# A change to a kernel

A Trainium2 kernel in raw Bass. Each change is traced through the code before it is run; then its result is given, and at the end why.

## The inputs

From the reference program:

~~~python
kernel_name = 'mk_seq_preln_d1_jaxref_r8_4fbdae'
_drawn_inputs = setup_inputs
def setup_inputs(seed: int=0):
    np.random.seed(seed)
    _w = jnp.asarray
    def _L0_attn_setup():
        import jax, jax.numpy as jnp
        import numpy as np
        DIM = 128
        NHEAD = 16
        HEAD_DIM = DIM // NHEAD
        def _rotate_half(t):
            h = t.shape[-1] // 2
            return jnp.concatenate([-t[..., h:], t[..., :h]], axis=-1)
        key = jax.random.key(seed)
        ks = jax.random.split(key, 5)
        B, N = (4, 256)
        return {'x': jax.random.normal(ks[0], (B, N, DIM), dtype=jnp.float32), 'qkv_w': jax.random.normal(ks[1], (3 * DIM, DIM), dtype=jnp.float32) * 0.02, 'qkv_b': jax.random.normal(ks[2], (3 * DIM,), dtype=jnp.float32) * 0.02, 'proj_w': jax.random.normal(ks[3], (DIM, DIM), dtype=jnp.float32) * 0.02, 'proj_b': jax.random.normal(ks[4], (DIM,), dtype=jnp.float32) * 0.02}
    _L0_attn_in = _L0_attn_setup()
    def _L0_ffn_setup():
        import jax, jax.numpy as jnp
        import numpy as np
        B, S, H, E = (2, 1024, 128, 8)
        SCALE = 0.5
        key = jax.random.key(seed)
        k1, k2 = jax.random.split(key)
        x = jax.random.normal(k1, (B, S, H), dtype=jnp.float32)
        gate_w = jax.random.normal(k2, (E, H), dtype=jnp.float32) * 0.02
        coeff = SCALE * (1.0 + 0.05 * jnp.arange(E, dtype=jnp.float32))
        expert_w = coeff[:, None, None] * jnp.eye(H, dtype=jnp.float32)
        return {'x': x, 'gate_w': gate_w, 'expert_w': expert_w}
    _L0_ffn_in = _L0_ffn_setup()
    _d = {'L0_attn_x': _L0_attn_in['x'], 'L0_attn_qkv_w': _L0_attn_in['qkv_w'], 'L0_attn_qkv_b': _L0_attn_in['qkv_b'], 'L0_attn_proj_w': _L0_attn_in['proj_w'], 'L0_attn_proj_b': _L0_attn_in['proj_b'], 'L0_ffn_gate_w': _L0_ffn_in['gate_w'], 'L0_ffn_expert_w': _L0_ffn_in['expert_w']}
    _x0 = _d['L0_attn_x']
    _d['L0_attn_x'] = jax.random.normal(jax.random.fold_in(jax.random.key(seed), 1), (4, 1024, 128), dtype=_x0.dtype)
    del _x0
    return _d
def setup_inputs(seed=0):
    import zlib
    import numpy as np
    out = dict(_drawn_inputs(seed))
    spreads = {}
    factors = {'L0_attn_qkv_w': 8.0, 'L0_attn_qkv_b': 8.0, 'L0_attn_proj_w': 8.0, 'L0_attn_proj_b': 2.721}
    for name, (base, spread) in spreads.items():
        noise = np.random.default_rng([zlib.crc32(name.encode()), seed]).standard_normal(out[name].shape)
        drawn = base * np.exp(spread * noise) if base else spread * noise
        out[name] = jnp.asarray(drawn.astype(out[name].dtype))
    for name, factor in factors.items():
        out[name] = (out[name] * factor).astype(out[name].dtype)
    return out
~~~

## The kernel

This version passes the check below. Parts that the changes do not touch are left out, as marked.

~~~python
import concourse.bass as bass
from concourse import mybir
from contextlib import ExitStack
P = 128
B, N, D = 4, 1024, 128
H, HD = 16, 8
E = 8
TILES = B * N // P
TPB = N // P
HALF = 512
UT = HALF // P
HEADS = B * H
SCALE = float(HD) ** -0.5
EPS = 1e-5
OR = HD + 1
CG = 32
# ... lines 17 to 24 stand in the diff
QH = 4
# ... lines 26 to 39 stand in the diff
    with ctx:
        def sb(name, shape, dt=f32):
            return ctx.enter_context(nc.sbuf_tensor(name, shape, dt))
        def pb(name, shape, dt=f32):
            return ctx.enter_context(nc.psum_tensor(name, shape, dt))
        def sem(name):
            return ctx.enter_context(nc.semaphore(name))
        x_sb = sb("x_sb", [P, TILES, D])
        v_all = sb("v_all", [P, TILES, D])
        ident_rot = sb("ident_rot", [P, 2, P])
        ident = ident_rot[:, 0, :]
        ident_bf = sb("ident_bf", [P, P], bf16)
        cos_t = sb("cos_t", [P, N])
        sin_t = sb("sin_t", [P, N])
# ... lines 54 to 61 left out
        gw_nat = sb("gw_nat", [E, D])
        gw_t = sb("gw_t", [P, E])
        ew_nat = sb("ew_nat", [P, E, D])
        ew_t = sb("ew_t", [P, E, D])
        rank = sb("rank", [P, UT, E])
# ... lines 67 to 71 left out
        rstd = sb("rstd", [P, TILES])
        xn = sb("xn", [P, 2, UT, D])
        xn_t = sb("xn_t", [P, 2, HALF])
        rc = sb("rc", [P, 2, 2, HALF])
# ... lines 76 to 94 stand in the diff
        a_t = rope
        x1 = res1[:, :, :].rearrange("p g (t d) -> p g t d", d=D)
        z = xn
        z_t = xn_t
        x1z = sb("x1z", [P, 2, UT, D])
# ... lines 100 to 108 left out
        y_all = prob[:, 0:4, :, :].rearrange("p s a (b d) -> p (s a b) d", d=D)
        sel = prob[:, 4:6, :, :].rearrange("p s a (b d) -> p s (a b) d", d=D)
        sel2 = prob[:, 6:8, :, :].rearrange("p g a (b c d) -> p g (a b) c d", c=2, d=D)
        ps_nat = [pb(f"ps_nat{i}", [P, HALF]) for i in range(2)]
        ps_s = [pb(f"ps_s{i}", [P, 2 * HALF]) for i in range(2)]
# ... lines 114 to 120 stand in the diff
        s_bn, s_mv, s_std, s_rstd = sem("bn_stats"), sem("mean_var"), sem("std"), sem("rstd")
        s_xn, s_xt_ps, s_xt_sb = sem("xn_made"), sem("xn_t_in_psum"), sem("xn_t_in_sbuf")
# ... lines 123 to 133 stand in the diff
        t_at = [sem("attn_staged_even"), sem("attn_staged_odd")]
        t_an, t_y_ps = sem("attn_normalised"), sem("proj_in_psum")
        t_x1, t_bn, t_mv, t_std, t_rstd, t_z = sem("x1_made"), sem("t_bn_stats"), sem("t_mean_var"), sem("t_std"), sem("t_rstd"), sem("z_made")
        t_zt_ps, t_zt_sb, t_g_ps = sem("z_t_in_psum"), sem("z_t_in_sbuf"), sem("gate_in_psum")
# ... lines 138 to 144 stand in the diff
        def at(t, off, base, it):
            q, u = divmod(t - off, STEPS)
            if isinstance(base, int) and not 0 <= base + q < QUADS:
                return None, 0, 0, 0
            return base + q, q % 2, it + q // 2, u
        def turns(eng, turn, peel=1):
            turn(0, 0, 2 * peel * STEPS)
            with eng.Fori(peel, QUADS // 2) as it:
                turn(it * 2, it, 2 * STEPS)
            turn(QUADS, QUADS // 2, T_DEN + 1)
        def sums_at(rows, g):
            return rows.rearrange("c (j n) -> c j n", j=H)[:, bass.ds((g % (H // QH)) * QH, QH), bass.ds((g // (H // QH)) * BLOCK, BLOCK)]
        def need(eng, semaphore, count):
# ... lines 158 to 163 stand in the diff
                unit(n, n % 2, 2)
            with eng.Fori(peel, UNITS // 2 - 1) as it:
                for g in range(2):
                    unit(it * 2 + g, g, 2)
            unit(UNITS - 2, 0, 1)
            unit(UNITS - 1, 1, 0)
        @block.sync
        def _(sp):
            sp.dma_start(x_sb[:, 0:TPB, :], x[0].rearrange("(t p) d -> p t d", p=P)).then_inc(s_x0, 16)
            sp.dma_start(x_sb[:, TPB:TILES, :], x[1:B].rearrange("b (t p) d -> p (b t) d", p=P)).then_inc(s_x, 16)
            sp.dma_start(w_nat[:, :, :], qkv_w.rearrange("(c p) d -> p c d", p=P)).then_inc(s_wqkv, 16)
            sp.dma_start(b_cols[:, :], qkv_b[0:2 * D].rearrange("(c p) -> p c", p=P), allow_slow_non_contiguous=True).then_inc(s_wqkv, 16)
            sp.dma_start(ident_rot[:, :, :], ident_rot_c).then_inc(s_wqkv, 16)
            sp.dma_start(pw_nat[:, :], proj_w).then_inc(s_wtail, 16)
            sp.dma_start(gw_nat[:, :], gate_w).then_inc(s_wtail, 16)
            sp.dma_start(ew_nat[:, :, :], expert_w.rearrange("e f h -> f e h")).then_inc(s_wtail, 16)
            sp.dma_start(cos_t[:, :], cos_c).then_inc(s_const, 16)
            sp.dma_start(sin_t[:, :], sin_c).then_inc(s_const, 16)
# ... lines 182 to 187 stand in the diff
                        if s == 0:
                            sp.wait_ge(s_hi, f * 2 + qk + 1)
                        elif s == 1:
# ... lines 191 to 264 stand in the diff
                tok = bass.ds(n * HALF, HALF)
                sp.dma_start(a_raw[:, g, :], heads_t[:, 0:HD, tok]).then_inc(t_at[g], 16)
                sp.dma_start(a_rden[:, g, :], rden_t[:, tok].rearrange("c (a n) -> c a n", a=1).broadcast_to((GROUPS_C, HD, HALF))).then_inc(t_at[g], 16)
# ... lines 268 to 276 stand in the diff
            def store(n, g, ahead):
                if ahead == 2:
                    sp.wait_ge(t_an, n + 1)
                    stage(n + 2, g)
                sp.wait_ge(t_out, n + 1)
                sp.dma_start(out_t[:, bass.ds(n * UT, UT), :], y_all[:, bass.ds(n * UT, UT), :]).then_inc(s_out, 16)
            units(sp, store)
            sp.wait_ge(s_out, 16 * UNITS)
        @block.gpsimd
        def _(pool):
            nc.gpsimd.memset(eps_c[:, :], EPS).then_inc(s_eps, 1)
# ... lines 288 to 298 stand in the diff
                for qk in range(2):
                    pool.wait_ge(s_rc, f * 2 + qk + 1 + 2)
                    nc.gpsimd.tensor_tensor(rope[:, qk, :], rc[:, qk, 0, :], rc[:, qk, 1, :], ALU.add).then_inc(s_rope, 1)
                for qk in range(2):
                    pool.wait_ge(s_hi, f * 2 + qk + 1)
                    nc.gpsimd.tensor_tensor(res1[:, qk, :], rope[:, qk, :], split_sb[:, qk, 0, :], ALU.subtract).then_inc(s_res, 1)
                for qk in range(2):
                    pool.wait_ge(s_mid, f * 2 + qk + 1)
# ... lines 307 to 312 stand in the diff
                                      .rearrange("p t (j d) -> p t j d", d=HD)).then_inc(s_vr, 1)
# ... lines 314 to 337 stand in the diff
            def combine(n, g, ahead):
                pool.wait_ge(t_z, n + 1)
                need(pool, t_out, n - 1)
                nc.gpsimd.tensor_tensor(x1z[:, g, :, :], x1[:, g, :, :], z[:, g, :, :], ALU.add).then_inc(t_x1z, 1)
# ... lines 342 to 354 left out
        def _(act):
            act.wait_ge(s_ewt_ps, 1)
            nc.scalar.activation(ew_t[:, :, :].rearrange("p e d -> p (e d)"), ps_s[0][:, :], ACT.Copy).then_inc(s_ewt_sb, 1)
# ... lines 358 to 361 left out
            def xt_copy(f, g):
                act.wait_ge(s_xt_ps, f + 1)
                nc.scalar.activation(xn_t[:, g, :], ps_m[:, :], ACT.Copy).then_inc(s_xt_sb, 1)
            def high_middle(f, g, ahead):
                for qk in range(2):
                    act.wait_ge(s_rope, f * 2 + qk + 1 + 2)
                    act.wait_ge(s_parts[qk], 16 * SPLITS * (f + 1))
                    nc.scalar.activation(split_sb[:, qk, 0, :], rope[:, qk, :], ACT.Copy).then_inc(s_hi, 1)
                if ahead:
                    xt_copy(f + 1, 1 - g)
                for qk in range(2):
                    act.wait_ge(s_res, f * 2 + qk + 1)
                    nc.scalar.activation(split_sb[:, qk, 1, :], res1[:, qk, :], ACT.Copy).then_inc(s_mid, 1)
            xt_copy(0, 0)
            units(act, high_middle)
            def turn(base, it, steps):
                for t in range(steps):
                    g, par, k, u = at(t, S_OFF, base, it)
                    if g is not None:
                        if u % LUMP == 0:
                            need(act, s_pv, g * (STEPS // LUMP) + u // LUMP - SLOTS // LUMP + 1)
                        act.wait_ge(s_sc, g * STEPS + u + 1)
                        nc.scalar.activation(prob[:, u % SLOTS, :, :].rearrange("p a q -> p (a q)"), ps_s[u % 2][:, :], ACT.Exp, scale=SCALE).then_inc(s_exp, 1)
# ... lines 385 to 398 stand in the diff
                nc.scalar.activation(stdt[:, g, :], mvt[:, g, :, 1], ACT.Sqrt, bias=eps_c[:, :]).then_inc(t_std, 1)
            def z_copy(n, g):
                act.wait_ge(t_zt_ps, n + 1)
                nc.scalar.activation(z_t[:, g, :], ps_m[:, :], ACT.Copy).then_inc(t_zt_sb, 1)
            def select(n, g, t):
                act.wait_ge(t_e_ps, n * UT + t + 1)
                act.wait_ge(t_oh, n + 1)
                need(act, t_s2, n * UT + t - 1)
                for e in range(EV, E):
                    ins = nc.scalar.activation(sel[:, t % 2, e, :], ps_s[t % 2][:, e * D:(e + 1) * D], ACT.Copy, scale=onehot[:, g, t, e:e + 1])
                ins.then_inc(t_selA, 1)
# ... lines 410 to 418 left out
            root(0, 0)
            z_copy(0, 0)
            units(act, tail_unit, 1)
        @block.vector
# ... lines 423 to 433 stand in the diff
            nc.vector.tensor_copy(b_qk[:, :, :].rearrange("p a b -> p (a b)"), ps_nat[1][:, P:P + 4]).then_inc(s_wt_sb, 1)
            dve.wait_ge(s_pgt_ps, 1)
            nc.vector.tensor_copy(pw_t[:, :], ps_nat[1][:, 2 * P:3 * P])
            nc.vector.tensor_copy(gw_t[:, :], ps_nat[1][:, 3 * P:3 * P + E]).then_inc(s_pgt_sb, 1)
            for c, (first, end) in enumerate(STATS):
                dve.wait_ge((s_x0, s_x)[c], 16)
                with dve.Fori(first // UT, end // UT) as it:
                    for t in range(UT):
                        nc.vector.bn_stats(bn6[:, bass.ds(it * UT + t, 1), :].rearrange("p a s -> p (a s)"), x_sb[:, bass.ds(it * UT + t, 1), :].rearrange("p a d -> p (a d)")).then_inc(s_bn, 1)
# ... lines 443 to 449 left out
            dve.wait_ge(s_const, 48)
            def normalise(f, g):
                for t in range(UT):
                    c = f * UT + t
                    ins = nc.vector.tensor_scalar(xn[:, g, t, :], x_sb[:, bass.ds(c, 1), :].rearrange("p a d -> p (a d)"),
                                                  mv[:, bass.ds(c, 1), 0:1].rearrange("p a s -> p (a s)"), rstd[:, bass.ds(c, 1)], ALU.subtract, ALU.mult)
                ins.then_inc(s_xn, 1)
            def rotate(f, g, ahead):
                if ahead:
                    normalise(f + 1, 1 - g)
                for qk in range(2):
                    n = f * 2 + qk
                    dve.wait_ge(s_qk_ps, n + 1)
                    dve.wait_ge(s_rope, n + 1)
                    for a, table in ((0, cos_t), (1, sin_t)):
                        to = rc[:, qk, a, :] if qk else rc[:, qk, a, :].rearrange("p (c r) -> p r c", r=HALF_R)
                        src, tab = ps_s[qk][:, a * HALF:(a + 1) * HALF], table[:, g * HALF:(g + 1) * HALF]
                        if not qk:
                            src, tab = src.rearrange("p (r c) -> p r c", r=HALF_R), tab.rearrange("p (r c) -> p r c", r=HALF_R)
                        ins = nc.vector.scalar_tensor_tensor(to, src, b_qk[:, a, qk:qk + 1], tab, ALU.add, ALU.mult)
                    ins.then_inc(s_rc, 1)
                dve.wait_ge(s_v_ps, f + 1)
                nc.vector.tensor_tensor(v_all[:, bass.ds(f * UT, UT), :], ps_o[:, :].rearrange("p (t d) -> p t d", t=UT),
# ... lines 473 to 478 stand in the diff
                nc.vector.reciprocal(rden[:, par, :], den[:, par, :]).then_inc(s_rd, 1)
            def turn(base, it, steps):
                for t in range(steps):
                    g, par, k, u = at(t, 0, base, it)
                    if g is not None:
                        if u == 0:
                            need(dve, s_neg, g - 1)
# ... lines 486 to 496 stand in the diff
            turns(dve, turn, 2)
            def residual(n, g):
                dve.wait_ge(t_y_ps, n + 1)
                nc.vector.tensor_tensor(x1[:, g, :, :], ps_o[:, :].rearrange("p (t d) -> p t d", t=UT), x_sb[:, bass.ds(n * UT, UT), :], ALU.add).then_inc(t_x1, 1)
# ... lines 501 to 507 left out
            def second_norm(n, g):
# ... lines 509 to 511 left out
                for t in range(UT):
                    ins = nc.vector.tensor_scalar(z[:, g, t, :], x1[:, g, t, :], mvt[:, g, t, 0:1], rstdt[:, g, t:t + 1], ALU.subtract, ALU.mult)
                ins.then_inc(t_z, 1)
            def choose(n, g):
# ... lines 516 to 518 left out
                nc.vector.tensor_reduce(best[:, g, :], gate, AX.X, ALU.max).then_inc(t_best, 1)
                dve.wait_ge(t_best, n + 1)
                nc.vector.tensor_tensor(hit[:, g, :, :], gate, best[:, g, :].rearrange("p (t a) -> p t a", a=1).broadcast_to(over), ALU.is_equal).then_inc(t_hit, 1)
                dve.wait_ge(t_hit, n + 1)
                nc.vector.tensor_tensor(rnk[:, g, :, :], hit[:, g, :, :], rank[:, :, :], ALU.mult).then_inc(t_rnk, 1)
                dve.wait_ge(t_rnk, n + 1)
                nc.vector.tensor_reduce(brnk[:, g, :], rnk[:, g, :, :], AX.X, ALU.max).then_inc(t_brnk, 1)
                dve.wait_ge(t_brnk, n + 1)
                nc.vector.tensor_tensor(onehot[:, g, :, :], rnk[:, g, :, :], brnk[:, g, :].rearrange("p (t a) -> p t a", a=1).broadcast_to(over), ALU.is_equal).then_inc(t_oh, 1)
            def select(n, g, t):
# ... lines 529 to 531 left out
                nc.vector.tensor_tensor(sel[:, t % 2, 0:EV, :], ps_s[t % 2][:, 0:EV * D].rearrange("p (e d) -> p e d", d=D),
                                        onehot[:, g, t, 0:EV].rearrange("p (e a) -> p e a", a=1).broadcast_to((P, EV, D)), ALU.mult).then_inc(t_selV, 1)
            def finish(n, g):
# ... lines 535 to 538 left out
                nc.vector.tensor_tensor(y_all[:, bass.ds(n * UT, UT), :], sel2[:, g, :, 0, :], x1z[:, g, :, :], ALU.add).then_inc(t_out, 1)
            def tail_unit(n, g, ahead):
                select(n, g, 0)
                if not isinstance(n, int) or n > 0:
# ... lines 543 to 545 left out
                select(n, g, 1)
                if ahead:
                    second_norm(n + 1, 1 - g)
                select(n, g, 2)
# ... lines 550 to 556 stand in the diff
            choose(0, 0)
            invert(QUADS - 1, 1)
            units(dve, tail_unit, 1)
            finish(UNITS - 1, 1)
        @block.tensor
        def _(pe):
            mm = nc.tensor.matmul
            pe.wait_ge(s_wqkv, 48)
            id_rot = ident_rot[:, :, :].rearrange("p a f -> p (a f)")
            for qk in range(2):
                mm(ps_nat[0][:, qk * 2 * P:(qk + 1) * 2 * P], w_nat[:, qk, :], id_rot, start=True, stop=True)
            mm(ps_nat[1][:, 0:P], w_nat[:, 2, :], ident, start=True, stop=True)
            for a in range(2):
                ins = mm(ps_nat[1][:, P + 2 * a:P + 2 * a + 2], ident_rot[:, a, :], b_cols[:, :], start=True, stop=True)
            ins.then_inc(s_wt_ps, 1)
            pe.wait_ge(s_wtail, 48)
            pe.wait_ge(s_wt_sb, 1)
            nc.tensor.transpose(ps_nat[1][:, 2 * P:3 * P], pw_nat[:, :], ident)
            nc.tensor.transpose(ps_nat[1][:, 3 * P:3 * P + E], gw_nat[:, :], ident_rot[0:E, 0, 0:E]).then_inc(s_pgt_ps, 1)
            for e in range(E):
                ins = nc.tensor.transpose(ps_s[0][:, e * P:(e + 1) * P], ew_nat[:, e, :], ident)
            ins.then_inc(s_ewt_ps, 1)
            def tokens_t(f, g):
                pe.wait_ge(s_xn, f + 1)
                for t in range(UT):
                    ins = nc.tensor.transpose(ps_m[:, t * P:(t + 1) * P], xn[:, g, t, :], ident)
                ins.then_inc(s_xt_ps, 1)
            def project(f, g, ahead):
                pe.wait_ge(s_xt_sb, f + 1)
                for qk in range(2):
                    pe.wait_ge(s_rc, f * 2 + qk + 1)
                    for a in range(2):
                        ins = mm(ps_s[qk][:, a * HALF:(a + 1) * HALF], w_t[:, 2 * qk + a, :], xn_t[:, g, :], start=True, stop=True)
                    ins.then_inc(s_qk_ps, 1)
                    if ahead and qk == 0:
                        tokens_t(f + 1, 1 - g)
                pe.wait_ge(s_v_sb, f + 1)
                for t in range(UT):
                    ins = mm(ps_o[:, t * P:(t + 1) * P], xn_t[:, g, t * P:(t + 1) * P], w_t[:, 4, :], start=True, stop=True)
                ins.then_inc(s_v_ps, 1)
            tokens_t(0, 0)
            pe.wait_ge(s_ewt_sb, 1)
            pe.wait_ge(s_pgt_sb, 1)
            units(pe, project)
# ... lines 601 to 628 stand in the diff
                        half = u // (STEPS // 2)
                        if u == 0:
                            pe.wait_ge(s_vr, g + 1)
                        if u % (STEPS // 2) == 0:
                            need(pe, s_o, g * 2 + half)
                        pe.wait_ge(s_exp, g * STEPS + u + LUMP)
                        for n in range(0, LUMP, 2):
                            tile, slot = (u + n) // 2 % TPB, (u + n) % SLOTS
                            for j in range(QH):
                                ins = mm(ps_o[j * CG:(j + 1) * CG, :], v_ring[:, par, tile, j, :], prob[:, slot + j // 2, j % 2, :],
                                         start=tile == 0, stop=tile == TPB - 1)
                        ins.then_inc(s_pv, 1)
                    g, par, k, u = at(t, T_MAX, base, it)
# ... lines 642 to 648 stand in the diff
                for t in range(UT):
                    ins = mm(ps_o[:, t * P:(t + 1) * P], a_t[:, g, t * P:(t + 1) * P], pw_t[:, :], start=True, stop=True)
                ins.then_inc(t_y_ps, 1)
            def gates(n, g):
                pe.wait_ge(t_z, n + 1)
                for t in range(UT):
                    ins = nc.tensor.transpose(ps_m[:, t * P:(t + 1) * P], z[:, g, t, :], ident)
                ins.then_inc(t_zt_ps, 1)
                pe.wait_ge(t_zt_sb, n + 1)
                for t in range(UT):
                    ins = mm(ps_m[:, t * E:(t + 1) * E], z_t[:, g, t * P:(t + 1) * P], gw_t[:, :], start=True, stop=True)
                ins.then_inc(t_g_ps, 1)
            def experts(n, g, t):
                need(pe, t_selV, n * UT + t - 1)
                need(pe, t_selA, n * UT + t - 1)
                for half in range(2):
                    ins = mm(ps_s[t % 2][:, half * HALF:(half + 1) * HALF], z_t[:, g, t * P:(t + 1) * P],
                             ew_t[:, half * 4:(half + 1) * 4, :].rearrange("p e d -> p (e d)"), start=True, stop=True)
                ins.then_inc(t_e_ps, 1)
# ... lines 668 to 676 left out
            pe.wait_ge(s_o, 2 * QUADS)
# ... lines 678 to 681 left out
def _constants():
    import numpy as np
    f = np.arange(P)
    id_rot = np.zeros((P, 2, P), np.float32)
    id_rot[f, 0, f] = 1.0
    low = f % HD < HD // 2
    id_rot[np.where(low, f + HD // 2, f - HD // 2), 1, f] = np.where(low, -1.0, 1.0)
# ... lines 689 to 695 stand in the diff
    from concourse import mybir as _mybir
    from concourse.bass_utils import run_bass_kernel_spmd as _run
    nc = _bacc.Bacc("TRN2", target_bir_lowering=False, num_devices=1)
    arrays, args = {}, []
    for name in _INS:
        arrays[f"in_{name}"] = _np.ascontiguousarray(inputs[name])
    for name, a in _constants().items():
        arrays[f"const_{name}"] = _np.ascontiguousarray(a)
# ... lines 704 to 712 stand in the diff
~~~

## The check

Each version is built for the chip and then run in the instruction-level simulator with its race detector on. The run must end, and the outputs must be finite and agree with the reference within bounds. A version can fail by a data race, a semaphore race, a deadlock, NaN or inf, wrong values, a read of memory that it has not written, or a refusal by the build. The simulator fills memory that was never written with NaN and refuses most reads of bytes that still belong to an earlier tile. The race detector takes semaphore waits and drains, with what follows from them, as order. Queue order serves between TensorE's matmuls and transposes, except in the row-tile case below; on another engine it does not order a compute instruction's write after an earlier compute instruction's read, whatever the distance. It also counts as data races, when nothing orders them, two engines on one PSUM bank and 32-partition quadrant, reads included; two matmuls from different row tiles of one tiling mode into one bank and quadrant; and two Pool instructions in which different Q7 cores both read or both write the same 16 partitions, the cores being counted from each operand's start partition. A wait on an engine's compute instruction covers its earlier compute instructions. Most reads of SBUF or PSUM bytes last written under another tensor's name are refused, padding included.

## Change 1, to the kernel above

~~~diff
--- before.py
+++ after.py
@@ -17,8 +17,9 @@
 Q_PARTS = [0, 1, 2, 0, 1, 0]
 K_PARTS = [0, 0, 0, 1, 1, 2]
 SPLITS = 3
-SROWS = len(Q_PARTS) * HD
-CROWS = SROWS + SPLITS
+PAIR = 2
+SROWS = len(Q_PARTS) * PAIR * HD
+BLOCK_AT = [K_PARTS.index(s) * PAIR * HD for s in range(SPLITS)]
 GROUPS_C = P // HD
 HALF_R = HALF // GROUPS_C
 BLOCK = N // GROUPS_C
@@ -26,14 +27,14 @@
 QUADS = HEADS // QH
 STEPS = 32
 LAG_S = 12
-LUMP = 4
+LUMP = 2
 S_OFF = STEPS + LAG_S
-V_OFF = S_OFF + LUMP
+V_OFF = S_OFF + LUMP + 1
 T_DEN = V_OFF + STEPS + 8
 T_MAX = STEPS + 1
 SLOTS = 8
 EV = E // 2
-def layer_kernel(nc, x, qkv_w, qkv_b, proj_w, proj_b, gate_w, expert_w, ident_rot_c, cos_c, sin_c, rank_c, out, parts, heads_t, rden_t):
+def layer_kernel(nc, x, qkv_w, qkv_b, proj_w, proj_b, gate_w, expert_w, ident_rot_c, cos_c, sin_c, rank_c, mine_c, out, parts, max_rows, heads_t, rden_t):
     f32, bf16 = mybir.dt.float32, mybir.dt.bfloat16
     ALU, ACT, AX = mybir.AluOpType, mybir.ActivationFunctionType, mybir.AxisListType
     ctx = ExitStack()
@@ -76,19 +77,21 @@
         rope = sb("rope", [P, 2, HALF])
         res1 = sb("res1", [P, 2, HALF])
         split_sb = sb("split_sb", [P, 2, SPLITS, HALF], bf16)
-        q_mx = sb("q_mx", [P, 2 * QH, N], bf16)
-        k_mx = sb("k_mx", [P, 4, N], bf16)
-        q_sc = sb("q_sc", [P, 4, N], bf16)
-        k_sc = sb("k_sc", [P, 2 * QH, N], bf16)
+        mine = sb("mine", [P, PAIR])
+        q_in = sb("q_in", [P, 2, N], bf16)
+        q_mx = sb("q_mx", [P, 2, 2, PAIR, N], bf16)
+        k_mx = sb("k_mx", [P, 2, 2, N], bf16)
+        q_sc = sb("q_sc", [P, 2, 2, N], bf16)
+        k_sc = sb("k_sc", [P, 2, 2, PAIR, N], bf16)
         prob = sb("prob", [P, SLOTS, 2, HALF])
         v_ring = sb("v_ring", [P, 2, TPB, QH, CG])
-        mx = sb("mx", [P, 2, QH, TPB, 2])
-        mneg = sb("mneg", [P, 2, QH, TPB])
-        mres = sb("mres", [P, 2, QH, TPB])
-        zeros = sb("zeros", [P, QH, TPB])
-        msp = sb("msp", [P, 2, QH, SPLITS, TPB], bf16)
+        mx = sb("mx", [P, 2, PAIR, 2, TPB, 2])
+        mneg = sb("mneg", [P, 2, PAIR, 2, TPB])
+        mres = sb("mres", [P, 2, PAIR, 2, TPB])
+        zeros = sb("zeros", [P, PAIR, 2, TPB])
+        msp = sb("msp", [P, 2, PAIR, SPLITS, 2, TPB], bf16)
         ms_t = sb("ms_t", [QH * SPLITS * TPB, 2, P], bf16)
-        o_sb = sb("o_sb", [P, 2, HALF])
+        o_sb = sb("o_sb", [P, 2, 2, HALF])
         den = sb("den", [QH * GROUPS_C, 2, BLOCK])
         rden = sb("rden", [QH * GROUPS_C, 2, BLOCK])
         a_raw, a_rden = rc[:, 0, :, :], rc[:, 1, :, :]
@@ -114,7 +117,7 @@
         ps_o = pb("ps_o", [P, HALF])
         ps_m = pb("ps_m", [P, HALF])
         ps_mt = ps_m[0:QH * SPLITS * TPB, 0:P // 2].bitcast(bf16)
-        s_x0, s_x, s_const, s_wqkv, s_wtail, s_ones, s_zeros = sem("first_batch_loaded"), sem("x_loaded"), sem("consts_loaded"), sem("qkv_w_loaded"), sem("tail_w_loaded"), sem("ones_set"), sem("zeros_set")
+        s_x0, s_x, s_const, s_wqkv, s_wtail, s_zeros = sem("first_batch_loaded"), sem("x_loaded"), sem("consts_loaded"), sem("qkv_w_loaded"), sem("tail_w_loaded"), sem("unused_rows_set")
         s_idbf, s_rows, s_eps = sem("ident_bf_made"), sem("tail_rows_loaded"), sem("eps_set")
         s_pgt_ps, s_pgt_sb, s_ewt_ps, s_ewt_sb = sem("pw_gw_t_in_psum"), sem("pw_gw_t_in_sbuf"), sem("ew_t_in_psum"), sem("ew_t_in_sbuf")
         s_wt_ps, s_wt_sb = sem("w_t_in_psum"), sem("w_t_in_sbuf")
@@ -123,11 +126,12 @@
         s_qk_ps, s_v_ps, s_rc, s_v_sb = sem("qk_in_psum"), sem("v_in_psum"), sem("rotary_products"), sem("v_in_sbuf")
         s_rope, s_hi, s_res, s_mid, s_lo = sem("rope_made"), sem("high_part"), sem("first_residue"), sem("middle_part"), sem("low_part")
         s_parts = [sem("parts_stored_even"), sem("parts_stored_odd")]
-        s_mstack = [sem("max_stack_even"), sem("max_stack_odd")]
-        s_sstack = [sem("score_stack_even"), sem("score_stack_odd")]
+        s_qin, s_qpad, s_kpad = sem("q_in_loaded"), sem("q_mx_made"), sem("k_sc_made")
+        s_kmx = [sem("k_mx_loaded_even"), sem("k_mx_loaded_odd")]
+        s_qsc = [sem("q_sc_loaded_even"), sem("q_sc_loaded_odd")]
         s_nat, s_mx, s_neg, s_mh, s_mr, s_mm, s_msp = sem("max_scores_in_psum"), sem("max_taken"), sem("max_negated"), sem("max_high"), sem("max_residue"), sem("max_middle"), sem("max_split")
         s_mt_ps, s_mt_sb = sem("max_rows_in_psum"), sem("max_rows_in_sbuf")
-        s_mrow = [sem("max_rows_placed_even"), sem("max_rows_placed_odd")]
+        s_mdram, s_mrow = sem("max_rows_in_dram"), sem("max_rows_placed")
         s_sc, s_exp, s_pv, s_vr, s_o = sem("scores_in_psum"), sem("exp_done"), sem("lump_done"), sem("v_ring_filled"), sem("half_in_sbuf")
         s_den, s_rd, s_rdst = sem("den_loaded"), sem("den_inverted"), sem("rden_stored")
         s_xb = sem("x_biased")
@@ -138,7 +142,7 @@
         t_hit, t_best, t_rnk, t_brnk, t_oh = sem("best_hit"), sem("best_score"), sem("ranked"), sem("best_rank"), sem("onehot_made")
         t_x1z, t_e_ps, t_selV, t_selA = sem("x1_plus_z"), sem("experts_in_psum"), sem("selected_by_vector"), sem("selected_by_scalar")
         t_s4, t_s2, t_s1, t_out = sem("summed_to_4"), sem("summed_to_2"), sem("summed_to_1"), sem("out_made")
-        s_ost = [sem("first_half_stored"), sem("second_half_stored")]
+        s_ost = [sem("quad_stored_even"), sem("quad_stored_odd")]
         s_out = sem("out_stored")
         out_t = out.rearrange("b (t p) d -> p (b t) d", p=P)
         block = ctx.enter_context(nc.Block())
@@ -158,6 +162,7 @@
             if not isinstance(count, int) or count > 0:
                 eng.wait_ge(semaphore, count)
         UNITS = TILES // UT
+        LOADS = SPLITS * 2
         STATS = [(0, TPB), (TPB, TILES)]
         def units(eng, unit, peel=0):
             for n in range(2 * peel):
@@ -182,6 +187,7 @@
             sp.dma_start(vb_row[:, :], qkv_b[2 * D:3 * D].rearrange("(a d) -> a d", a=1).broadcast_to((P, D))).then_inc(s_const, 16)
             sp.dma_start(pb_row[:, :], proj_b.rearrange("(a d) -> a d", a=1).broadcast_to((P, D))).then_inc(s_rows, 16)
             sp.dma_start(rank[:, :, :], rank_c).then_inc(s_rows, 16)
+            sp.dma_start(mine[:, :], mine_c).then_inc(s_rows, 16)
             def park(f):
                 for s in range(SPLITS):
                     for qk in range(2):
@@ -191,74 +197,73 @@
                             sp.wait_ge(s_mid, f * 2 + qk + 1)
                         else:
                             sp.wait_ge(s_lo, f * 2 + qk + 1)
-                        sp.dma_start(parts[qk, :, s, :, bass.ds(f * HALF, HALF)], split_sb[:, qk, s, :]).then_inc(s_parts[qk], 16)
+                        sp.dma_start(parts[qk, s, :, bass.ds(f * HALF, HALF)], split_sb[:, qk, s, :]).then_inc(s_parts[qk], 16)
             def parked(units_done):
                 for qk in range(2):
                     sp.wait_ge(s_parts[qk], 16 * SPLITS * (units_done + 1))
-            def load_stacks(g, par, q_to, k_to, stationary, signal):
+            def load_stack(qk, g, to, signal):
+                cols = bass.ds((g // (H // QH)) * N, N)
+                for s in range(SPLITS):
+                    meets = SPLITS - s
+                    for pair in range(2):
+                        feats = bass.ds(((g % (H // QH)) * 2 + pair) * PAIR * HD, PAIR * HD)
+                        src = parts[1, s:s + 1, feats, cols].broadcast_to((meets, PAIR * HD, N)) if qk else parts[0, 0:meets, feats, cols]
+                        sp.dma_start(to[BLOCK_AT[s]:BLOCK_AT[s] + meets * PAIR * HD, pair, :], src).then_inc(signal, 16)
+            def store_quad(g, par):
+                tok = [((g % (H // QH)) * QH + j) * (N // QH) + (g // (H // QH)) * BLOCK for j in range(QH)]
+                sp.wait_ge(s_o, g * 2 + 2)
                 for j in range(QH):
-                    h = (g % (H // QH)) * QH + j
-                    row = 64 * (j % 2)
-                    q_at, k_at = [par * QH + j if to is stationary else par * 2 + j // 2 for to in (q_to, k_to)]
-                    for s in range(SPLITS):
-                        k = SPLITS - s
-                        rows = slice(row + K_PARTS.index(s) * HD, row + (K_PARTS.index(s) + k) * HD)
-                        col = bass.ds((g // (H // QH)) * N, N)
-                        sp.dma_start(q_to[rows, q_at, :], parts[0, bass.ds(h, 1), 0:k, :, col].rearrange("a s d n -> (a s d) n")).then_inc(signal, 16)
-                        sp.dma_start(k_to[rows, k_at, :], parts[1, bass.ds(h, 1), s, :, col].broadcast_to((k, HD, N))).then_inc(signal, 16)
-            def store_half(g, half):
-                tok = [((g % (H // QH)) * QH + j) * (N // QH) + (g // (H // QH)) * BLOCK for j in range(QH)]
-                sp.wait_ge(s_o, g * 2 + half + 1)
-                for j in range(QH):
-                    sp.dma_start(heads_t[half * 8:(half + 1) * 8, :, bass.ds(tok[j], BLOCK)].rearrange("c o r -> o c r"),
-                                 o_sb[j * CG:j * CG + OR, half, :].rearrange("o (c r) -> o c r", r=BLOCK)).then_inc(s_ost[half], 16)
-            def load_sums(g, par):
+                    sp.dma_start(heads_t[:, :, bass.ds(tok[j], BLOCK)].rearrange("c o r -> o c r"),
+                                 o_sb[j * CG:j * CG + OR, par, :, :].rearrange("o h (c r) -> o (h c) r", r=BLOCK)).then_inc(s_ost[par], 16)
+            def load_sums(g, par, k):
                 sums = sums_at(heads_t[:, HD, :], g)
-                for half in range(2):
-                    sp.wait_ge(s_ost[half], 16 * QH * (g + 1))
+                sp.wait_ge(s_ost[par], 16 * QH * (k + 1))
                 sp.dma_start(den[:, par, :], sums).then_inc(s_den, 16)
             def store_inverted(g, par):
                 sp.dma_start(sums_at(rden_t, g), rden[:, par, :]).then_inc(s_rdst, 16)
-            def feed(g, par, last=False):
+            def feed(g, par, k, last=False):
+                later = not isinstance(g, int) or g > 1
                 if not last:
-                    need(sp, s_nat, g * STEPS * 2)
-                    load_stacks(g + 1, 1 - par, q_mx, k_mx, q_mx, s_mstack[1 - par])
+                    if isinstance(g, int) and g == 0:
+                        sp.wait_ge(s_qpad, 1)
+                        load_stack(0, g + 1, q_in, s_qin)
+                        load_stack(1, g + 1, k_mx[:, 1 - par, :, :], s_kmx[1 - par])
+                    else:
+                        sp.wait_ge(s_qpad, g + 1)
+                        load_stack(0, g + 1, q_in, s_qin)
+                        sp.wait_ge(s_nat, g * STEPS * 2)
+                        sp.wait_ge(s_kpad, g)
+                        load_stack(1, g + 1, k_mx[:, 1 - par, :, :], s_kmx[1 - par])
                 need(sp, s_sc, (g - 1) * STEPS)
-                load_stacks(g, par, q_sc, k_sc, k_sc, s_sstack[par])
-                if not isinstance(g, int) or g > 1:
-                    store_half(g - 2, 1)
-                    load_sums(g - 2, par)
+                load_stack(0, g, q_sc[:, par, :, :], s_qsc[par])
+                if later:
+                    store_quad(g - 2, par)
+                    load_sums(g - 2, par, k - 1)
                     sp.wait_ge(s_rd, g - 1)
                 sp.wait_ge(s_mt_sb, g + 1)
-                for j in range(QH):
-                    row = 64 * (j % 2) + SROWS
-                    for s in range(SPLITS):
-                        src = (j * SPLITS + s) * TPB
-                        sp.dma_start(q_sc[row + s:row + s + 1, par * 2 + j // 2, :].rearrange("a (t q) -> a t q", q=P),
-                                     ms_t[src:src + TPB, par, :]).then_inc(s_mrow[par], 16)
-                if not isinstance(g, int) or g > 1:
+                sp.dma_start(max_rows[par], ms_t[:, par, :]).then_inc(s_mdram, 16)
+                sp.wait_ge(s_mdram, 16 * (g + 1))
+                sp.dma_start(q_sc[SROWS:SROWS + PAIR * SPLITS, par, :, :].rearrange("r a n -> r (a n)"), max_rows[par].rearrange("(r c) q -> r (c q)", r=PAIR * SPLITS)).then_inc(s_mrow, 16)
+                if later:
                     store_inverted(g - 2, par)
-                if not isinstance(g, int) or g > 0:
-                    store_half(g - 1, 0)
             for f in range(2):
                 park(f)
             parked(2)
             sp.wait_ge(s_zeros, 1)
-            load_stacks(0, 0, q_mx, k_mx, q_mx, s_mstack[0])
+            load_stack(0, 0, q_in, s_qin)
+            load_stack(1, 0, k_mx[:, 0, :, :], s_kmx[0])
             with sp.Fori(2, UNITS) as f:
                 park(f)
-            sp.wait_ge(s_zeros, 2)
-            sp.wait_ge(s_ones, 1)
             parked(UNITS)
             for g in range(2):
-                feed(g, g)
+                feed(g, g, 0)
             with sp.Fori(1, QUADS // 2 - 1) as it:
                 for g in range(2):
-                    feed(it * 2 + g, g)
+                    feed(it * 2 + g, g, it)
             for g in range(QUADS - 2, QUADS):
-                feed(g, g % 2, g == QUADS - 1)
-            store_half(QUADS - 2, 1)
-            load_sums(QUADS - 2, 0)
+                feed(g, g % 2, QUADS // 2 - 1, g == QUADS - 1)
+            store_quad(QUADS - 2, 0)
+            load_sums(QUADS - 2, 0, QUADS // 2 - 1)
             sp.wait_ge(s_rd, QUADS - 1)
             store_inverted(QUADS - 2, 0)
             def stage(n, g):
@@ -268,9 +273,8 @@
             sp.wait_ge(s_rdst, 16 * (QUADS - 1))
             for n in range(2):
                 stage(n, n)
-            for half in range(2):
-                store_half(QUADS - 1, half)
-            load_sums(QUADS - 1, 1)
+            store_quad(QUADS - 1, 1)
+            load_sums(QUADS - 1, 1, QUADS // 2 - 1)
             sp.wait_ge(s_rd, QUADS)
             store_inverted(QUADS - 1, 1)
             sp.wait_ge(s_rdst, 16 * QUADS)
@@ -288,11 +292,8 @@
             for qk in range(2):
                 nc.gpsimd.memset(credit[:, qk:qk + 1], 0.0).then_inc(s_parts[qk], 16 * SPLITS)
             nc.gpsimd.memset(credit[:, 4:5], 0.0).then_inc(s_rope, 2)
-            nc.gpsimd.memset(zeros[:, :, :], 0.0)
+            nc.gpsimd.memset(zeros[:, :, :, :], 0.0)
             nc.gpsimd.memset(v_ring[:, :, :, :, :], 1.0)
-            nc.gpsimd.memset(q_mx[:, :, :], 0.0)
-            nc.gpsimd.memset(k_mx[:, :, :], 0.0).then_inc(s_zeros, 1)
-            nc.gpsimd.memset(q_sc[:, :, :], 0.0).then_inc(s_zeros, 1)
             pool.wait_ge(s_wqkv, 48)
             nc.gpsimd.tensor_copy(ident_bf[:, :], ident).then_inc(s_idbf, 1)
             def residues(f, g, ahead):
@@ -307,6 +308,8 @@
                     nc.gpsimd.tensor_tensor(split_sb[:, qk, 2, :], res1[:, qk, :], split_sb[:, qk, 1, :], ALU.subtract).then_inc(s_lo, 1)
             units(pool, residues)
             pool.wait_ge(s_v_sb, UNITS + 1)
+            pool.wait_ge(s_rows, 48)
+            pool.wait_ge(s_xn, UNITS)
             def values(g, p):
                 need(pool, s_pv, (g - 1) * (STEPS // LUMP))
                 nc.gpsimd.tensor_copy(v_ring[:, p, :, :, 0:HD], v_all[:, bass.ds((g // (H // QH)) * TPB, TPB), bass.ds((g % (H // QH)) * QH * HD, QH * HD)]
@@ -314,24 +317,36 @@
             def split_max(g, p):
                 pool.wait_ge(s_neg, g + 1)
                 need(pool, s_mt_ps, g - 1)
-                nc.gpsimd.tensor_tensor(msp[:, p, :, 0, :], mneg[:, p, :, :], zeros[:, :, :], ALU.subtract).then_inc(s_mh, 1)
+                high, middle, low = [msp[:, p, :, s, :, :] for s in range(SPLITS)]
+                nc.gpsimd.tensor_tensor(high, mneg[:, p, :, :, :], zeros[:, :, :, :], ALU.subtract).then_inc(s_mh, 1)
                 pool.wait_ge(s_mh, g + 1)
-                nc.gpsimd.tensor_tensor(mres[:, p, :, :], mneg[:, p, :, :], msp[:, p, :, 0, :], ALU.subtract).then_inc(s_mr, 1)
+                nc.gpsimd.tensor_tensor(mres[:, p, :, :, :], mneg[:, p, :, :, :], high, ALU.subtract).then_inc(s_mr, 1)
                 pool.wait_ge(s_mr, g + 1)
-                nc.gpsimd.tensor_tensor(msp[:, p, :, 1, :], mres[:, p, :, :], zeros[:, :, :], ALU.subtract).then_inc(s_mm, 1)
+                nc.gpsimd.tensor_tensor(middle, mres[:, p, :, :, :], zeros[:, :, :, :], ALU.subtract).then_inc(s_mm, 1)
                 pool.wait_ge(s_mm, g + 1)
-                nc.gpsimd.tensor_tensor(msp[:, p, :, 2, :], mres[:, p, :, :], msp[:, p, :, 1, :], ALU.subtract).then_inc(s_msp, 1)
-            def quad(g, p):
+                nc.gpsimd.tensor_tensor(low, mres[:, p, :, :, :], middle, ALU.subtract).then_inc(s_msp, 1)
+            def only_mine(to, stack):
+                for j in range(PAIR):
+                    ins = nc.gpsimd.tensor_tensor(to[:, :, j, :], stack, mine[:, j:j + 1].rearrange("p (a b) -> p a b", a=1).broadcast_to((P, 2, N)), ALU.mult)
+                return ins
+            def quad(g, p, k, last=False):
+                pool.wait_ge(s_kmx[p], 16 * LOADS * (k + 1))
+                need(pool, s_sc, (g - 1) * STEPS)
+                only_mine(k_sc[:, p, :, :, :], k_mx[:, p, :, :]).then_inc(s_kpad, 1)
+                if not last:
+                    pool.wait_ge(s_qin, 16 * LOADS * (g + 2))
+                    need(pool, s_nat, g * STEPS * 2)
+                    only_mine(q_mx[:, 1 - p, :, :, :], q_in[:, :, :]).then_inc(s_qpad, 1)
                 values(g, p)
                 split_max(g, p)
-            quad(0, 0)
-            pool.wait_ge(s_rows, 32)
-            pool.wait_ge(s_xn, UNITS)
             nc.gpsimd.tensor_tensor(x_sb[:, :, :], x_sb[:, :, :], pb_row[:, :].rearrange("p (a d) -> p a d", a=1).broadcast_to((P, TILES, D)), ALU.add).then_inc(s_xb, 1)
-            quad(1, 1)
-            with pool.Fori(1, QUADS // 2) as it:
+            for p in range(2):
+                quad(p, p, 0)
+            with pool.Fori(1, QUADS // 2 - 1) as it:
                 for p in range(2):
-                    quad(it * 2 + p, p)
+                    quad(it * 2 + p, p, it)
+            for p in range(2):
+                quad(QUADS - 2 + p, p, QUADS // 2 - 1, p == 1)
             def normalise(n, g):
                 pool.wait_ge(t_at[g], 32 * ((n - g) // 2 + 1))
                 nc.gpsimd.tensor_tensor(a_t[:, g, :], a_raw[:, g, :], a_rden[:, g, :], ALU.mult).then_inc(t_an, 1)
@@ -385,14 +400,14 @@
                     g, par, k, u = at(t, T_MAX, base, it)
                     if g is not None and u == 0:
                         act.wait_ge(s_mt_ps, g + 1)
-                        need(act, s_mrow[par], 16 * SPLITS * QH * k)
+                        need(act, s_mdram, 16 * (g - 1))
                         nc.scalar.activation(ms_t[:, par, :], ps_mt, ACT.Copy).then_inc(s_mt_sb, 1)
                     g, par, k, u = at(t, V_OFF + 1, base, it)
                     if g is not None and u % (STEPS // 2) == STEPS // 2 - LUMP:
                         half = u // (STEPS // 2)
                         act.wait_ge(s_pv, (g * 2 + half + 1) * (STEPS // 2 // LUMP))
-                        need(act, s_ost[half], 16 * QH * g)
-                        nc.scalar.activation(o_sb[:, half, :], ps_o[:, :], ACT.Copy).then_inc(s_o, 1)
+                        need(act, s_ost[par], 16 * QH * k)
+                        nc.scalar.activation(o_sb[:, par, half, :], ps_o[:, :], ACT.Copy).then_inc(s_o, 1)
             turns(act, turn)
             def root(n, g):
                 act.wait_ge(t_mv, n * UT + UT)
@@ -423,11 +438,9 @@
         def _(dve):
             nc.vector.memset(credit[:, 2:3], 0.0).then_inc(s_rc, 2)
             nc.vector.memset(credit[:, 3:4], 0.0).then_inc(s_v_sb, 1)
-            for j in range(2):
-                mine, other = [k_sc[64 * (i % 2):64 * (i % 2) + 64, :, :].rearrange("p (a j) n -> p a j n", j=2)[:, :, j, :] for i in (j, j + 1)]
-                nc.vector.memset(other, 0.0)
-                ins = nc.vector.memset(mine, 1.0)
-            ins.then_inc(s_ones, 1)
+            nc.vector.memset(q_in[SROWS:P, :, :], 0.0)
+            nc.vector.memset(q_sc[SROWS:P, :, :, :], 0.0)
+            nc.vector.memset(k_mx[SROWS:P, :, :, :], 1.0).then_inc(s_zeros, 1)
             dve.wait_ge(s_wt_ps, 1)
             nc.vector.tensor_copy(w_t[:, 0:4, :].rearrange("p c d -> p (c d)"), ps_nat[0][:, :])
             nc.vector.tensor_copy(w_t[:, 4, :], ps_nat[1][:, 0:P])
@@ -473,6 +486,11 @@
                                         vb_row[:, :].rearrange("p (a d) -> p a d", a=1).broadcast_to((P, UT, D)), ALU.add).then_inc(s_v_sb, 1)
             normalise(0, 0)
             units(dve, rotate)
+            dve.wait_ge(s_rows, 48)
+            dve.wait_ge(s_qin, 16 * LOADS)
+            for j in range(PAIR):
+                ins = nc.vector.tensor_scalar(q_mx[:, 0, :, j, :], q_in[:, :, :], mine[:, j:j + 1], None, ALU.mult)
+            ins.then_inc(s_qpad, 1)
             def invert(g, par):
                 dve.wait_ge(s_den, 16 * (g + 1))
                 need(dve, s_rdst, 16 * (g - 1))
@@ -486,11 +504,11 @@
                         pair, half, tile = u % 2, u // 2 % 2, u // 4
                         for j in range(2):
                             dve.wait_ge(s_nat, (g * STEPS + u) * 2 + j + 1)
-                            nc.vector.tensor_reduce(mx[:, par, pair * 2 + j, tile, half:half + 1], ps_nat[j][:, :], AX.X, ALU.max).then_inc(s_mx, 1)
+                            nc.vector.tensor_reduce(mx[:, par, j, pair, tile, half:half + 1], ps_nat[j][:, :], AX.X, ALU.max).then_inc(s_mx, 1)
                         if u == STEPS - 1:
                             dve.wait_ge(s_mx, (g + 1) * STEPS * 2)
                             need(dve, s_msp, g - 1)
-                            nc.vector.tensor_reduce(mneg[:, par, :, :], mx[:, par, :, :, :], AX.X, ALU.max, negate=True).then_inc(s_neg, 1)
+                            nc.vector.tensor_reduce(mneg[:, par, :, :, :], mx[:, par, :, :, :, :], AX.X, ALU.max, negate=True).then_inc(s_neg, 1)
                     g, par, k, u = at(t, T_DEN, base, it)
                     if g is not None and u == 0 and not (isinstance(g, int) and g == QUADS - 1):
                         invert(g, par)
@@ -550,7 +568,7 @@
                 if ahead:
                     choose(n + 1, 1 - g)
                 select(n, g, 3)
-            dve.wait_ge(s_rows, 32)
+            dve.wait_ge(s_rows, 48)
             dve.wait_ge(s_xb, 1)
             residual(0, 0)
             second_norm(0, 0)
@@ -601,28 +619,30 @@
             pe.wait_ge(s_rc, 2 * UNITS + 2)
             pe.wait_ge(s_v_sb, UNITS + 1)
             pe.wait_ge(s_idbf, 1)
-            q_by_c = q_sc[:, :, :].rearrange("p a (u c r) -> p a c u r", u=2, r=HALF_R)
+            q_by_c = q_sc[:, :, :, :].rearrange("p g a (u c r) -> p g a c u r", u=2, r=HALF_R)
             def turn(base, it, steps):
                 for t in range(steps):
                     g, par, k, u = at(t, 0, base, it)
                     if g is not None:
                         pair, half, tile = u % 2, u // 2 % 2, u // 4
                         if u == 0:
-                            pe.wait_ge(s_mstack[par], 16 * 2 * SPLITS * QH * (k + 1))
+                            pe.wait_ge(s_kmx[par], 16 * LOADS * (k + 1))
+                            pe.wait_ge(s_qpad, g + 1)
                         for j in range(2):
                             need(pe, s_mx, (g * STEPS + u) * 2 + j - 1)
-                            mm(ps_nat[j][:, :], q_mx[:, par * QH + pair * 2 + j, tile * P:(tile + 1) * P], k_mx[:, par * 2 + pair, half * HALF:(half + 1) * HALF],
+                            mm(ps_nat[j][:, :], q_mx[:, par, pair, j, tile * P:(tile + 1) * P], k_mx[:, par, pair, half * HALF:(half + 1) * HALF],
                                start=True, stop=True).then_inc(s_nat, 1)
                     g, par, k, u = at(t, S_OFF, base, it)
                     if g is not None:
                         pair, tile, half = u % 2, u // 2 % TPB, u // (2 * TPB)
                         if u == 0:
-                            pe.wait_ge(s_sstack[par], 16 * 2 * SPLITS * QH * (k + 1))
-                            pe.wait_ge(s_mrow[par], 16 * SPLITS * QH * (k + 1))
+                            pe.wait_ge(s_qsc[par], 16 * LOADS * (k + 1))
+                            pe.wait_ge(s_kpad, g + 1)
+                            pe.wait_ge(s_mrow, 16 * (g + 1))
                         need(pe, s_exp, g * STEPS + u - 1)
                         for j in range(2):
-                            ins = mm(ps_s[u % 2][:, j * HALF:(j + 1) * HALF], k_sc[:, par * QH + pair * 2 + j, tile * P:(tile + 1) * P],
-                                     q_by_c[:, par * 2 + pair, half * 8:(half + 1) * 8, :, :], start=True, stop=True)
+                            ins = mm(ps_s[u % 2][:, j * HALF:(j + 1) * HALF], k_sc[:, par, pair, j, tile * P:(tile + 1) * P],
+                                     q_by_c[:, par, pair, half * 8:(half + 1) * 8, :, :], start=True, stop=True)
                         ins.then_inc(s_sc, 1)
                     g, par, k, u = at(t, V_OFF, base, it)
                     if g is not None and u % LUMP == 0:
@@ -642,7 +662,7 @@
                     if g is not None and u == 0:
                         pe.wait_ge(s_msp, g + 1)
                         need(pe, s_mt_sb, g)
-                        nc.tensor.transpose(ps_mt, msp[:, par, :, :, :].rearrange("p j s t -> p (j s t)"), ident_bf[:, :]).then_inc(s_mt_ps, 1)
+                        nc.tensor.transpose(ps_mt, msp[:, par, :, :, :, :].rearrange("p j s a t -> p (j s a t)"), ident_bf[:, :]).then_inc(s_mt_ps, 1)
             turns(pe, turn)
             def attn_proj(n, g):
                 pe.wait_ge(t_an, n + 1)
@@ -689,7 +709,11 @@
     inv_freq = (np.float32(1.0) / np.float32(10000.0) ** (np.arange(0, HD, 2, dtype=np.float32) / np.float32(HD))).astype(np.float32)
     angle = np.arange(N, dtype=np.float32)[None, :] * inv_freq[f % (HD // 2)][:, None]
     rank = np.tile(np.arange(E, 0, -1, dtype=np.float32), (P, UT, 1))
-    return {"ident_rot": id_rot, "cos": np.cos(angle, dtype=np.float32), "sin": np.sin(angle, dtype=np.float32), "rank": rank}
+    r = np.arange(SROWS + PAIR * SPLITS)
+    whose = np.where(r < SROWS, r // HD % PAIR, (r - SROWS) // SPLITS)
+    mine = np.zeros((P, PAIR), np.float32)
+    mine[r, whose] = 1.0
+    return {"ident_rot": id_rot, "cos": np.cos(angle, dtype=np.float32), "sin": np.sin(angle, dtype=np.float32), "rank": rank, "mine": mine}
 def kernel(**inputs):
     import numpy as _np
     import concourse.bacc as _bacc
@@ -704,9 +728,10 @@
     for name, a in arrays.items():
         args.append(nc.dram_tensor(name, a.shape, _mybir.dt.float32, kind="ExternalInput").ap())
     out = nc.dram_tensor("out_0", (B, N, D), _mybir.dt.float32, kind="ExternalOutput").ap()
-    parts = nc.dram_tensor("parts", (2, H, SPLITS, HD, B * N), _mybir.dt.bfloat16).ap()
+    parts = nc.dram_tensor("parts", (2, SPLITS, D, B * N), _mybir.dt.bfloat16).ap()
+    max_rows = nc.dram_tensor("max_rows", (2, QH * SPLITS * TPB, P), _mybir.dt.bfloat16).ap()
     heads_t = nc.dram_tensor("heads_t", (GROUPS_C, OR, B * N), _mybir.dt.float32).ap()
     rden_t = nc.dram_tensor("rden_t", (GROUPS_C, B * N), _mybir.dt.float32).ap()
-    layer_kernel(nc, *args, out, parts, heads_t, rden_t)
+    layer_kernel(nc, *args, out, parts, max_rows, heads_t, rden_t)
     r = _run(nc, [arrays], core_ids=[0])
     return r.results[0]["out_0"]
~~~

### Trace

1. The hunks in order.
- Constants: `PAIR=2`, `SROWS`=6·2·8=96, `BLOCK_AT`=[0,48,80], `LUMP` 4→2, `V_OFF`=47, `T_DEN`=87.
- Buffers: new `mine`, `q_in`; reshaped `q_mx`, `k_mx`, `q_sc`, `k_sc`, `mx`, `mneg`, `mres`, `zeros`, `msp`; `o_sb` doubled by parity.
- Semaphores: `s_ones`, `s_mstack`, `s_sstack` go; `s_qin`, `s_qpad`, `s_kpad`, `s_kmx`, `s_qsc`, `s_mdram` come; `s_mrow` is now single and `s_ost` is by parity.
- SP: `load_stack`, `store_quad`, the trip of the max rows through DRAM `max_rows`, new `feed`.
- Pool: its memsets go, `only_mine` and a new `quad` order come, and the `x_sb` add moves forward.
- ACT: waits for `ms_t` and `o_sb`. DVE: memsets, first `q_mx`, `mx` index. PE: waits and indices. Host: `mine`, `parts`, `max_rows`.

2. Do the stack rows line up? For s=0,1,2, `meets` is 3,2,1, so the rows are 0:48, 48:80, 80:96. Q takes parts 0..meets-1 and K repeats part s, giving the pairs of `Q_PARTS`/`K_PARTS`. Each group of 16 rows is two heads of 8. `feats` starts at ((g%4)·2+pair)·16, head (g%4)·4+2·pair. `mine` uses `r // HD % PAIR`: rows 0-7 head 0, rows 8-15 head 1. Both 48 and 80 are multiples of 16, so the parity holds in each block. Source (3,16,1024) and destination [48,1024] have equal counts, the form of the earlier (3,8,1024) into 24 rows.

3. Rows 96..127. `q_in` is 0 and `k_mx` is 1 there, so the max scores get 0. `k_sc = k_mx*mine` is 1 at 96-98 for j=0, at 99-101 for j=1, and 0 beyond. `q_sc` is 0 at 102-127. The 26 unused rows therefore hold finite zeros on both sides. The memsets precede `s_zeros`; SP waits for it before the first load, and the DVE, Pool and PE reads follow those loads' semaphores. No NaN source.

4. Is the order of the max rows right? `mx[:, par, j, pair, tile, half]` becomes `mneg` (j,a,t), then `msp` (j,s,a,t). The transpose gives partition (3j+s)·16+8a+t, 96 in all. `"(r c) q -> r (c q)"` with r=6 gives row 3j+s and column (8a+t)·128+q, which is `q_sc` row 96+3j+s, pair a. It matches `whose=(r-SROWS)//SPLITS`.

5. Operands. The reduce into `mneg` reads free shape (2,2,8,2), four free dims; the SBUF page of the Trainium skill describes a 4-D tensor layout with the channel count apart, and these dims are contiguous too. The `msp` writes have (2,2,8), three. The multiplies have SBUF operands only, all from partition 0, and `mine` broadcasts from [P,1,1]. DVE `tensor_scalar` with a `None` second scalar is the one new call form; its fp32 [P,1] scalar is legal. Multiplying bf16 by 0 or 1 is exact.

6. Is `q_in` overwritten early? DVE waits `s_qin`≥96, makes `q_mx[0]`, `s_qpad`=1. SP waits 1 and loads quad 1. Pool waits 96·(0+2)=192 and makes `q_mx[1]`, `s_qpad`=2. At g=7 SP waits 8 before loading quad 8, and Pool waits 864. Only one batch of six is in flight. `s_qpad` has increments from two engines: Pool's first follows `s_qin`≥192, which follows SP's wait on DVE's increment. No wait for 1 can be met by Pool's instead.

7. `k_mx` and `q_mx` reuse. `feed(1)` loads `k_mx[0]` after `s_nat`≥64 and `s_kpad`≥1, so PE and Pool have both read quad 0. Pool writes `q_mx[1-p]` for g+1 after `s_nat`≥64g, covering quad g-1, the last reader. `feed(15)` has `last` and `quad(15)` too, so neither waits for a load never made.

8. `k_sc` and `q_sc`. Pool and SP need `s_sc`≥32(g-1), which covers quad g-2 on the same parity. PE then waits `s_qsc`≥96(k+1), `s_kpad`≥g+1 and `s_mrow`≥16(g+1). Each is the full count.

9. Can `s_mrow` counts mix? The g+1 copy needs `s_mt_sb`≥g+2, from ACT after PE's transpose at step 32(g+1)+33, issued after PE's wait for `s_mrow` at 32g+44. One DMA is in flight. `max_rows[par]` is read only after `s_mdram`≥16(g+1), which the DMA page requires between dependent DMAs, and its rewrite at g+2 follows the same PE chain. `ms_t[par]` is rewritten after `s_mdram`≥16(g-1), quad g-2's store.

10. Lumps. Exp at even u needs 16g+u/2-3 lumps. For u=8 that is one, lump u=0, which frees slots 0 and 1 for u=8 and 9. PV reads slot u and u+1 after `s_exp`≥32g+u+2. `range(0, 2, 2)` gives n=0 with both pairs. The final lump of a half is u%16=14, where ACT waits 8 per half; PE's next half needs `s_o`≥2g+half. `ps_o` has no overlap.

11. `o_sb` and stores. `store_quad` waits `s_o`≥2g+2; `(h c)` is 16 groups with step 64, matching `heads_t`. ACT needs `s_ost[par]`≥64k. At offset 48 with q=-1, k is it-1 and g=2it-1, right. `load_sums(g-2,par,k-1)` waits 64k; the last, `load_sums(15,1,7)`, waits 512 = 8 stores of 64.

12. Deadlock over a middle quad, in PE steps. `feed(g)` meets `s_nat`≥64g at 32g, `s_sc`≥32(g-1) at 32g+11, `s_o` near 32g+14, and `s_rd`≥g-1 from DVE at 32g+23, whose `s_den` SP has issued. It then needs `s_mt_sb` at 32g+33, and PE wants `s_mrow` at 32g+44. Pool's `quad(g)` waits 32g+11, then the loads, then `s_pv` at 32g+13, then `s_neg` at 32g+31; PE wants `s_msp` at 32g+33 and `s_qpad`≥g+2 at 32g+32. Pool gives `s_qpad` before `split_max`. No cycle. At the tail, 88 steps reach t=55 and t=87: quad 15 is excluded and quad 16 is `None`, and `invert(QUADS-1, 1)` is separate.

13. Removed Pool memsets: does `zeros` still have a same-engine order? `zeros` and `v_ring` are set at the start. Later Pool instructions raise `s_rope`, DVE waits for it and raises `s_rc`, and Pool waits for that. This comes before `values` and `split_max`. `mres[p]` at g is rewritten after `s_mt_ps`≥g-1, which followed `s_msp`. The `x_sb` add waits `s_rows`≥48 and `s_xn`≥UNITS.

14. Space. `q_in` adds 4 KiB and `o_sb` 4 KiB; the four stacks keep 48 KiB. The named tensors come to roughly 195 KiB with an estimate for the left-out ones, so no exact total can be formed, but it is well clear of 208. PSUM is unchanged. The constant order `rank`, `mine` matches `rank_c, mine_c`.

15. No fault was found. The riskiest access is the reload of `k_mx` with two readers, closed by `sp.wait_ge(s_nat, g * STEPS * 2)` and `sp.wait_ge(s_kpad, g)`. The remaining doubt is a builder check on the new forms of access. The forecast is a pass.

Verdict before the run: it passes the check (chance of passing: 84 in 100).

### Result

The version passed the check.

## Why change 1 passed

A near version failed with a data race:

~~~text
RaceCondition: Serialization hazard (Pool instruction with Q7 core 6 writing SBUF partitions 96-111 then Pool instruction with Q7 core 0 writing SBUF partitions 96-111): the earlier instruction is Pool instruction #10 and engine Pool is only synchronized with Pool instructions through #4 when the current instruction issues; two Q7 cores both reading, or both writing, the same 16 SBUF partitions at the same time can corrupt data and hang the Pool engine (seen on trn2 hardware). Make the Pool engine wait for the earlier instruction's completion before it issues the current one.
Earlier instruction:
[cut]
~~~

From that version to this one:

~~~diff
--- before.py
+++ after.py
@@ -295,7 +295,4 @@
             nc.gpsimd.memset(zeros[:, :, :, :], 0.0)
             nc.gpsimd.memset(v_ring[:, :, :, :, :], 1.0)
-            nc.gpsimd.memset(q_in[SROWS:P, :, :], 0.0)
-            nc.gpsimd.memset(q_sc[SROWS:P, :, :, :], 0.0)
-            nc.gpsimd.memset(k_mx[SROWS:P, :, :, :], 1.0).then_inc(s_zeros, 1)
             pool.wait_ge(s_wqkv, 48)
             nc.gpsimd.tensor_copy(ident_bf[:, :], ident).then_inc(s_idbf, 1)
@@ -442,4 +439,7 @@
             nc.vector.memset(credit[:, 2:3], 0.0).then_inc(s_rc, 2)
             nc.vector.memset(credit[:, 3:4], 0.0).then_inc(s_v_sb, 1)
+            nc.vector.memset(q_in[SROWS:P, :, :], 0.0)
+            nc.vector.memset(q_sc[SROWS:P, :, :, :], 0.0)
+            nc.vector.memset(k_mx[SROWS:P, :, :, :], 1.0).then_inc(s_zeros, 1)
             dve.wait_ge(s_wt_ps, 1)
             nc.vector.tensor_copy(w_t[:, 0:4, :].rearrange("p c d -> p (c d)"), ps_nat[0][:, :])
~~~

The change replaces full-height clears of the stacks with fills of rows 96 to 127 only, `SROWS:P`. Those operands start at partition 96, and the easiest break is the choice of engine for them.

In the near version Pool made the fills, straight after `nc.gpsimd.memset(v_ring[:, :, :, :, :], 1.0)`, with no wait between. Cores are counted from the operand's start partition. In a Pool memset from partition 0, core 6 writes 96-111; in one from 96, core 0 writes them. The message names exactly these cores, with Pool ordered only through #4 while the earlier instruction is #10. The pair is likely the `v_ring` memset and the `q_in` memset; the instruction text is cut. The deciding rule comes from the message and the check's own text: two Pool instructions in which different cores write the same 16 partitions need a completion wait or an explicit drain between them.

Here `nc.vector.memset(q_in[SROWS:P, :, :], 0.0)` and its two neighbours run on VectorE, which has no such cores. The printed Pool operands all start at partition 0, so each core keeps its own partitions. SP still waits `s_zeros` before the first stack load, and the last fill, `k_mx`, raises it, covering the earlier two. The old kernel's Pool memsets were safe because they started at 0.

The trace in hindsight. The forecast was right. The decisive hazard was not examined: step 3 ordered the three fills through `s_zeros`, and step 13 ordered the remaining Pool memsets, but neither asked why rows starting at 96 are filled on VectorE. Step 5 noted operands "all from partition 0" without drawing the Q7 consequence. Steps 6 to 12 close the semaphore and reuse risks, and their counts hold on recount. Step 1's "its memsets go" is too wide: Pool loses only the three of `q_mx`, `k_mx` and `q_sc`, and keeps those of `zeros` and `v_ring`, as step 13 says. Step 14's "roughly 195 KiB" rests on left-out lines. The result settles step 15's doubt about the new forms of access, with step 5's `None` scalar and four-dim reduce among them, and step 14's open total of space, as far as build and simulator go; the chip is not run.

To carry over. When full-height Pool memsets become fills that start above partition 0, count the Q7 cores from each operand's start and look for a completion wait or an explicit drain between Pool neighbours on the same 16 partitions, or check that the fill sits on another engine.
